# A change to a kernel

A Trainium2 kernel in Tile. Each change is traced through the code before it is run; then its result is given, and at the end why.

## The inputs

The reference program's inputs, by name, type and shape:

~~~text
x: float32 [16, 1024, 256]
adj: int32 [1024, 1024]
L0_gnn_mlp1_w: float32 [256, 512]
L0_gnn_mlp1_b: float32 [512]
L0_gnn_mlp2_w: float32 [512, 256]
L0_gnn_mlp2_b: float32 [256]
L0_gnn_W_fc: float32 [512, 512]
L0_gnn_a_fc: float32 [1024, 1]
L0_gnn_W_hand: float32 [256, 256]
L0_gnn_a_hand: float32 [512, 1]
L1_gnn_W: float32 [256, 256]
L1_gnn_a: float32 [512, 1]
~~~

## The kernel

This version passes the check below. Parts that the changes do not touch are left out, as marked.

~~~python
from contextlib import ExitStack
import concourse.bass as bass
import concourse.tile as tile
from concourse import mybir
from concourse._compat import with_exitstack
from concourse.masks import make_identity
F32 = mybir.dt.float32
BF16 = mybir.dt.bfloat16
I32 = mybir.dt.int32
U8 = mybir.dt.uint8
AF = mybir.ActivationFunctionType
OP = mybir.AluOpType
AX = mybir.AxisListType
PSUM = bass.MemoryType.PSUM
P = 128
HALF = 512
BIG = 1.0e30
EPS = 1e-5
SLOPE_A = 0.2
# ... lines 20 to 25 left out
def fast_path(ctx: ExitStack, tc: tile.TileContext, alarm, x, adj, w1, b1, w2, b2, w_fc, a_fc,
              w_hand, a_hand, w_l1, a_l1, out):
    nc = tc.nc
    NB, N, F = x.shape
    H = w1.shape[1]
    NT = N // P
    FC = F // P
    HC = H // P
    NH = N // HALF
    TH = HALF // P
    R = H + 2
    K = H + 1
    const = ctx.enter_context(tc.tile_pool(name="const", bufs=1))
    big = ctx.enter_context(tc.tile_pool(name="big", bufs=1))
    work = ctx.enter_context(tc.tile_pool(name="work", bufs=2))
    small = ctx.enter_context(tc.tile_pool(name="small", bufs=3))
    psum = ctx.enter_context(tc.tile_pool(name="psum", bufs=1, space=PSUM))
    dram = ctx.enter_context(tc.tile_pool(name="dram", bufs=1, space=bass.MemoryType.DRAM))
    def mm_psum(name):
        return psum.tile([P, HALF], F32, tag="mm", name=name, bufs=4)
    def tr_psum(name):
        return psum.tile([P, HALF], F32, tag="tr", name=name, bufs=2)
    def bc_psum(name):
        return psum.tile([P, NH * HALF], F32, tag="bc", name=name, bufs=1)
# ... lines 50 to 64 left out
    nc.gpsimd.affine_select(out=upto, in_=upto, pattern=[[1, P]], compare_op=OP.is_ge, fill=0.0,
                            base=0, channel_multiplier=-1)
    after = const.tile([P, P], F32, name="after")
# ... lines 68 to 76 left out
    def attention_weight(src, vec, kc, fo, parts, name):
        per = fo // parts
        extra = 2 // parts
        lo = 0 if parts == 2 else extra
# ... lines 81 to 89 left out
    def weight_columns(t, a_bc, kc, fo, parts):
        per = fo // parts
        lo = 0 if parts == 2 else 2
# ... lines 93 to 106 left out
    wfc_sb, wfc_columns = attention_weight(w_fc, a_fc, HC, H, 2, "wfc_sb")
    adj_sb = []
    for lo, n, tag, bufs in ((0, 4, "resT", 2), (4, 2, "onat", 1), (6, 2, "x", 3)):
        if tag == "x":
            x_second = load_x(1, "xn")
        a_t = big.tile([P, n, N], I32, tag=tag, name=f"adj_{lo}", bufs=bufs)
# ... lines 113 to 116 left out
    wh_sb, wh_columns = attention_weight(w_hand, a_hand, FC, F, 1, "wh_sb")
    wl_sb, wl_columns = attention_weight(w_l1, a_l1, FC, F, 1, "wl_sb")
# ... lines 119 to 121 left out
    def less_columns():
# ... lines 123 to 128 left out
    sorted_d = [nc.dram_tensor(f"sorted{k}", [N, R], F32, kind="Internal").ap() for k in range(2)]
    fine_d = [dram.tile([N + 1, 2 * K], F32, name=f"fine{k}") for k in range(2)]
    coarse_d = [dram.tile([P + 1, 2 * K], F32, name=f"coarse{k}") for k in range(2)]
    zero = work.tile([1, K], F32, tag="carry", name="zero", bufs=2)
# ... lines 133 to 141 left out
    def build_masks(t):
        a_t = adj_sb[t]
        valid = work.tile([P, N], BF16, tag="part", name=f"valid_{t}")
        count = small.tile([P, 1], F32, tag="count", name=f"count_{t}")
        nc.vector.tensor_scalar(valid, a_t, 0.0, None, op0=OP.is_gt, op1=OP.add, accum_out=count)
        junk = work.tile([P, N], U8, tag="junk", name=f"low_{t}", bufs=1)
        nc.scalar.activation(junk, a_t, AF.Relu, scale=-1.0, accum_out=wrong[:, 0, t:t + 1])
        nc.vector.tensor_scalar(wrong[:, 1, t:t + 1], count, 0.5, None, op0=OP.is_lt)
        nc.vector.tensor_scalar(valid, valid, wrong[:, 1, t:t + 1], None, op0=OP.max)
        pt = psum.tile([P, NT, P], BF16, tag="tr", name=f"mask_ps_{t}", bufs=2)
# ... lines 152 to 156 left out
    PAIR = 2 * P
    NQ = N // PAIR
    ATT = 8
    def at(lo, hi, steps):
        for i, step in enumerate(steps):
            table.append((lo + (hi - lo) * i / len(steps), len(table), step))
# ... lines 163 to 166 left out
    def cols(t2d, first=0, n=None):
        n = t2d.shape[1] if n is None else n
        return [t2d[:, first + u:first + u + 1] for u in range(n)]
    def row_broadcast(dst, col):
        for u in range(len(col)):
            nc.tensor.transpose(dst[:, u * P:(u + 1) * P], col[u].to_broadcast([P, P]), ident)
    class Norm:
# ... lines 174 to 193 left out
        def turn(self, t):
            h, u = divmod(t, TH)
            if self.hT is None:
                self.hT = big.tile([P, FC, N], F32, tag="hT", name=f"hT{self.name}", bufs=2)
# ... lines 198 to 206 left out
        def stats_steps(self, h):
            return [partial(self.stats, t) for t in tiles(h)] + [partial(self.root, h)]
        def turn_at(self, t0, h, ahead=2.5):
            at(t0 - ahead, t0 - ahead + 1.6, [partial(self.center, t) for t in tiles(h)])
            at(t0, t0 + 0.1, [partial(self.turn, t) for t in tiles(h)])
# ... lines 212 to 215 left out
    class Masked:
# ... lines 217 to 222 left out
        def project(self, t):
# ... lines 224 to 229 left out
            hT = self.get_hT()
# ... lines 231 to 234 left out
        def extremes(self):
            f2 = self.hm[:, :, 1]
            self.ext = small.tile([P, 2], F32, tag="ext", name=f"ext{self.name}")
            nc.vector.tensor_reduce(self.ext[:, 0:1], f2, AX.X, OP.max)
            nc.vector.tensor_reduce(self.ext[:, 1:2], f2, AX.X, OP.min)
        def vectors(self):
            slope = self.slope
            f1, f2 = self.hm[:, :, 0], self.hm[:, :, 1]
            ext_ps = tr_psum(f"extps{self.name}")
            row_broadcast(ext_ps[:, :2 * P], cols(self.ext))
            top = small.tile([P, 4], F32, tag="top", name=f"top{self.name}")
            nc.vector.tensor_reduce(top[:, 0:1], ext_ps[:, :P], AX.X, OP.max)
            nc.vector.tensor_reduce(top[:, 1:2], ext_ps[:, P:2 * P], AX.X, OP.min)
            g = small.tile([P, NT], F32, tag="g", name=f"g{self.name}")
            nc.vector.tensor_scalar(g, f1, top[:, 0:1], 0.0, op0=OP.add, op1=OP.max)
            nc.vector.tensor_scalar(top[:, 2:3], top[:, 0:1], slope - 1.0, None, op0=OP.mult)
            nc.vector.tensor_scalar(top[:, 3:4], top[:, 0:1], -slope, None, op0=OP.mult)
            nc.vector.scalar_tensor_tensor(trouble[:, 1:2], top[:, 0:1], top[:, 1:2],
                                           trouble[:, 1:2], op0=OP.subtract, op1=OP.max)
            self.qwd = qwd = small.tile([P, 3, NT], F32, tag="qwd", name=f"qwd{self.name}")
            nc.scalar.activation(qwd[:, 0, :], g, AF.Exp, scale=slope - 1.0)
            nc.scalar.activation(qwd[:, 1, :], f2, AF.Exp, bias=top[:, 2:3], scale=1.0 - slope)
            nc.scalar.activation(qwd[:, 2, :], f2, AF.Exp, bias=top[:, 3:4], scale=slope)
            nc.vector.tensor_scalar_max(qwd[:, 1, :], qwd[:, 1, :], W_MIN)
            nc.vector.tensor_scalar_max(qwd[:, 2, :], qwd[:, 2, :], D_MIN)
        def row(self):
            rows_ps = bc_psum(f"rowsps{self.name}")
            row_broadcast(rows_ps, cols(self.qwd[:, 0, :]))
            self.rows = work.tile([P, N], F32, tag="rows", name=f"rows{self.name}")
            nc.scalar.copy(self.rows, rows_ps)
        def scale(self, j):
            h = self.hm[:, j, 2:2 + F + self.ONES]
            nc.scalar.activation(h, h, AF.Copy, scale=self.qwd[:, 2, j:j + 1])
        def weight(self, q, j):
            a_t = big.tile([P, PAIR], F32, tag="att", name=f"att{self.name}_{q}_{j}", bufs=ATT)
            nc.vector.scalar_tensor_tensor(a_t, self.rows[:, q * PAIR:(q + 1) * PAIR],
                                           self.qwd[:, 1, j:j + 1],
                                           edge[:, j, q * PAIR:(q + 1) * PAIR], op0=OP.max,
                                           op1=OP.mult)
            self.att[q, j] = a_t
        def product(self, q, j):
            for t in (2 * q, 2 * q + 1):
                if j == 0:
                    self.out[t] = mm_psum(f"o{self.name}_{t}")
                nc.tensor.matmul(self.out[t][:, :F + self.ONES],
                                 lhsT=self.att[q, j][:, (t % 2) * P:(t % 2 + 1) * P],
                                 rhs=self.hm[:, j, 2:2 + F + self.ONES], start=(j == 0),
                                 stop=(j == NT - 1))
    class Gnn0(Masked):
        ONES = 2
        def finish(self, t):
            ps, name = self.out[t], f"{self.name}_{t}"
            rec = small.tile([P, 2], F32, tag="rec2", name=f"rec{name}")
            nc.vector.reciprocal(rec, ps[:, F:F + 2])
            e = work.tile([P, F], F32, tag="e2", name=f"e{name}", bufs=3)
            pos = work.tile([P, F], F32, tag="e1", name=f"pos{name}")
            nc.scalar.activation(e, ps[:, :F], AF.Relu, scale=rec[:, 1:2])
            nc.scalar.activation(pos, ps[:, :F], AF.Relu, scale=rec[:, 0:1])
            self.out[t] = e, pos
        def combine(self, t, o_nat):
            e, pos = self.out[t]
            nc.scalar.activation(e, e, AF.Exp, scale=-1.0)
            nc.scalar.activation(e, e, AF.Exp, bias=neg1)
# ... lines 298 to 300 left out
        def update(self, t, xt):
            nc.vector.scalar_tensor_tensor(xt[:, t, :], self.out[t], 0.0, xt[:, t, :], op0=OP.max,
                                           op1=OP.add)
    class Gnn1(Masked):
        def finish(self, t):
            ps = self.out[t]
            rec = small.tile([P, 1], F32, tag="rec1", name=f"rec{self.name}_{t}")
            nc.vector.reciprocal(rec, ps[:, F:F + 1])
            r = work.tile([P, F], F32, tag="e1", name=f"r{self.name}_{t}")
            nc.scalar.activation(r, ps[:, :F], AF.Relu, scale=rec)
# ... lines 311 to 313 left out
        def store(self, h, xt, b):
            nc.sync.dma_start(out[b, h * HALF:(h + 1) * HALF, :].rearrange("(t p) f -> p t f", p=P),
                              xt[:, h * TH:(h + 1) * TH, :])
    class Dense:
        def __init__(self, b):
            self.b = b
            self.resT = self.h_nat = self.oT = self.o_nat = None
            self.hps = {}
            self.writers, self.readers = [], []
            self.parts = {}
            self.got = {}
            self.dens = {}
        def mlp1(self, h, c, hT):
            if self.resT is None:
                self.resT = big.tile([P, HC, N], F32, tag="resT", name=f"resT_{self.b}", bufs=2)
            ps = mm_psum(f"m1_{self.b}_{h}_{c}")
            for kc in range(FC):
                nc.tensor.matmul(ps, lhsT=w1_sb[:, kc, c * P:(c + 1) * P],
                                 rhs=hT[:, kc, h * HALF:(h + 1) * HALF],
                                 start=(kc == 0), stop=(kc == FC - 1))
            nc.scalar.activation(self.resT[:, c, h * HALF:(h + 1) * HALF], ps, AF.Relu,
                                 bias=b1_sb[:, c:c + 1])
        def project(self, t, g):
            if self.h_nat is None:
                self.h_nat = big.tile([P, NT, 2, F + 1], F32, tag="seq", name=f"hnat_{self.b}",
                                      bufs=2)
                self.fs = small.tile([P, 2, NT], F32, tag="fs", name=f"fs_{self.b}")
            ps = mm_psum(f"h_{self.b}_{t}_{g}")
            for kc in range(HC):
                nc.tensor.matmul(ps[:, :F + 1], lhsT=self.resT[:, kc, t * P:(t + 1) * P],
                                 rhs=wfc_sb[:, kc, g, :], start=(kc == 0), stop=(kc == HC - 1))
            nc.scalar.copy(self.h_nat[:, t, g, :], ps[:, :F + 1])
            if g == 0:
                nc.gpsimd.tensor_copy(self.fs[:, 0, t:t + 1], self.h_nat[:, t, 0, F:])
                nc.gpsimd.memset(self.h_nat[:, t, 0, F:], 1.0)
        def columns(self):
            nc.vector.tensor_copy(self.fs[:, 1, :], self.h_nat[:, :, 1, F])
            self.ext = small.tile([P, 1], F32, tag="extd", name=f"extd_{self.b}")
            nc.vector.tensor_reduce(self.ext, self.fs[:, 1, :], AX.X, OP.max)
        def row(self):
            b, ext = self.b, self.ext
            r2_ps = bc_psum(f"r2ps_{b}")
            row_broadcast(r2_ps, cols(self.fs[:, 1, :]))
            self.r2 = work.tile([P, N], F32, tag="rows", name=f"r2_{b}")
            nc.scalar.copy(self.r2, r2_ps)
            ext_ps = tr_psum(f"extdps_{b}")
            row_broadcast(ext_ps[:, :P], [ext])
            self.top = small.tile([P, 3], F32, tag="topd", name=f"topd_{b}")
            nc.vector.tensor_reduce(self.top[:, 0:1], ext_ps[:, :P], AX.X, OP.max)
            nc.vector.tensor_scalar(self.top[:, 1:2], self.top[:, 0:1], -1.0, None, op0=OP.mult)
            nc.vector.tensor_scalar(self.top[:, 2:3], self.top[:, 0:1], -SLOPE_A, None,
                                    op0=OP.mult)
# ... lines 366 to 368 left out
        def rank(self, t):
            r2, rank = self.r2, self.ranks
            s = self.fs[:, 1, t:t + 1]
            junk = work.tile([P, N], U8, tag="junk", name=f"junk_{self.b}_{t}", bufs=1)
            if t:
                nc.vector.tensor_scalar(junk[:, :t * P], r2[:, :t * P], s, None, op0=OP.is_le,
                                        op1=OP.add, accum_out=rank[:, 0, t:t + 1])
            nc.vector.tensor_scalar(junk[:, t * P:], r2[:, t * P:], s, None, op0=OP.is_lt,
                                    op1=OP.add, accum_out=rank[:, 1, t:t + 1])
            nc.vector.scalar_tensor_tensor(junk[:, t * P:(t + 1) * P], r2[:, t * P:(t + 1) * P], s,
                                           after, op0=OP.is_equal, op1=OP.mult,
                                           accum_out=rank[:, 2, t:t + 1])
            nc.vector.scalar_tensor_tensor(self.place[:, t:t + 1], rank[:, 0, t:t + 1],
                                           rank[:, 1, t:t + 1], rank[:, 2, t:t + 1], op0=OP.add,
                                           op1=OP.add)
        def scatter(self, t):
            made = nc.gpsimd.indirect_dma_start(
                out=sorted_d[self.b % 2],
                out_offset=bass.IndirectOffsetOnAxis(ap=self.place[:, t:t + 1], axis=0),
                in_=self.h_nat[:, t].rearrange("p g f -> p (g f)"), in_offset=None)
            if self.b >= 2:
                for reader in dense[self.b - 2].readers:
                    wait_for(made, reader, "the buffer is read")
            for other in self.writers:
                tc.declare_no_dep(made.ins, other.ins, query=mybir.DependencyQuery.ANY_SYNC,
                                  reason="distinct rows")
            self.writers.append(made)
        def query(self):
            f1 = self.fs[:, 0, :]
            self.q = small.tile([P, NT], F32, tag="qd", name=f"qd_{self.b}")
            nc.vector.tensor_scalar(self.q, f1, self.top[:, 0:1], 0.0, op0=OP.add, op1=OP.max)
            nc.scalar.activation(self.q, self.q, AF.Exp, scale=SLOPE_A - 1.0)
            self.signs = small.tile([P, NT], F32, tag="signs", name=f"signs_{self.b}")
        def sign(self, t):
            junk = work.tile([P, N], mybir.dt.int8, tag="junk2", name=f"junk2_{self.b}_{t}",
                             bufs=1)
            nc.scalar.activation(junk, self.r2, AF.Sign, bias=self.fs[:, 0, t:t + 1],
                                 accum_out=self.signs[:, t:t + 1])
        def count(self):
            self.k = k = small.tile([P, 2, NT], I32, tag="k", name=f"k_{self.b}")
            nc.vector.tensor_scalar(k[:, 0, :], self.signs, -0.5, N / 2, op0=OP.mult, op1=OP.add)
            nc.vector.tensor_scalar(k[:, 1, :], k[:, 0, :], 3, None, op0=OP.arith_shift_right)
        def read_sorted(self):
            self.xs = big.tile([P, NT, R], F32, tag="seq", name=f"xs_{self.b}", bufs=2)
            rows = sorted_d[self.b % 2].rearrange("(p r) f -> p r f", p=P)
            for h in range(2):
                reader = nc.sync.dma_start(self.xs[:, half(h)], rows[:, half(h)])
                for made in self.writers:
                    wait_for(reader, made, "rows of the buffer")
                self.readers.append(reader)
        def sums_begin(self):
            b = self.b
            self.bd = small.tile([P, 2, NT], F32, tag="bd", name=f"bd_{b}")
            self.tt = big.tile([P, NT, K], F32, tag="seq", name=f"tt_{b}", bufs=2)
            self.all_t = work.tile([P, K], F32, tag="part", name=f"all_{b}")
            nc.gpsimd.memset(self.tt[:, 0, :], 0.0)
        def sums_weights(self, h):
            f2 = self.xs[:, half(h), K]
            nc.scalar.activation(self.bd[:, 1, half(h)], f2, AF.Exp, bias=self.top[:, 2:3],
                                 scale=SLOPE_A)
            nc.scalar.activation(self.bd[:, 0, half(h)], f2, AF.Exp, bias=self.top[:, 1:2],
                                 scale=1.0)
        def sum_before(self, r):
            xs, bd, tt = self.xs, self.bd, self.tt
            if r == 0:
                nc.vector.tensor_scalar(tt[:, 1, :], xs[:, 0, :K], bd[:, 1, 0:1], None, op0=OP.mult)
            else:
                nc.vector.scalar_tensor_tensor(tt[:, r + 1, :] if r + 1 < NT else self.all_t,
                                               xs[:, r, :K], bd[:, 1, r:r + 1], tt[:, r, :],
                                               op0=OP.mult, op1=OP.add)
        def write_before(self):
            nc.sync.dma_start(fine_d[self.b % 2][:N, :K].rearrange("(p r) f -> p r f", p=P),
                              self.tt)
        def sum_behind(self, r):
            xs, bd = self.xs, self.bd
            if r == NT - 1:
                nc.vector.tensor_scalar(xs[:, r, :K], xs[:, r, :K], bd[:, 0, r:r + 1], None,
                                        op0=OP.mult)
            else:
                nc.vector.scalar_tensor_tensor(xs[:, r, :K], xs[:, r, :K], bd[:, 0, r:r + 1],
                                               xs[:, r + 1, :K], op0=OP.mult, op1=OP.add)
        def write_behind(self):
            nc.sync.dma_start(fine_d[self.b % 2][:N, K:].rearrange("(p r) f -> p r f", p=P),
                              self.xs[:, :, :K])
        def carry(self, s):
            lhsT, total = ((upto, self.all_t), (after, self.xs[:, 0, :]))[s]
            carry = work.tile([P, K], F32, tag="carry", name=f"carry_{self.b}_{s}", bufs=2)
            for lo, n in ((0, F + 1), (F + 1, F)):
                ps = mm_psum(f"carry_{self.b}_{s}_{lo}")
                nc.tensor.matmul(ps[:, :n], lhsT=lhsT, rhs=total[:, lo:lo + n], start=True,
                                 stop=True)
                nc.scalar.copy(carry[:, lo:lo + n], ps[:, :n])
            coarse = coarse_d[self.b % 2]
            nc.sync.dma_start(coarse[:P, K:] if s else coarse[1:P + 1, :K], carry)
        def gather(self, h, coarse, u):
            if h not in self.got:
                self.got[h] = big.tile([P, TH, 2 * K], F32, tag="seq", name=f"got_{self.b}_{h}",
                                       bufs=2)
            t = h * TH + u
            nc.gpsimd.indirect_dma_start(
                out=self.got[h][:, u, :], out_offset=None,
                in_=(coarse_d if coarse else fine_d)[self.b % 2][:, :],
                in_offset=bass.IndirectOffsetOnAxis(ap=self.k[:, coarse, t:t + 1], axis=0),
                **({"compute_op": OP.add} if coarse else {}))
        def share(self, h):
            got = self.got[h]
            qh = self.q[:, h * TH:(h + 1) * TH]
            den = self.dens[h] = small.tile([P, 2, TH], F32, tag="den", name=f"den_{self.b}_{h}")
            nc.vector.tensor_mul(den[:, 0, :], got[:, :, F], qh)
            nc.vector.tensor_add(den[:, 0, :], den[:, 0, :], got[:, :, K + F])
            nc.vector.reciprocal(den[:, 0, :], den[:, 0, :])
            nc.vector.tensor_mul(den[:, 1, :], den[:, 0, :], qh)
        def mean(self, h, u):
            got, den, name = self.got[h], self.dens[h], f"{self.b}_{h}_{u}"
            part = work.tile([P, K], F32, tag="part", name=f"part_{name}")
            nc.scalar.activation(part, got[:, u, :K], AF.Copy, scale=den[:, 1, u:u + 1])
# ... lines 485 to 490 stand in the diff
            for u in range(TH):
                nc.tensor.transpose(ps[:, u * P:(u + 1) * P], self.hps[h, u][:, lo:lo + P], ident)
            e = work.tile([P, HALF], F32, tag="e2", name=f"e_{self.b}_{h}_{c}", bufs=3)
            nc.vector.tensor_scalar_min(e, ps, 0.0)
            nc.scalar.activation(e, e, AF.Exp)
            nc.scalar.activation(e, e, AF.Exp, bias=neg1)
            self.parts[h, c] = ps, e
        def merge_end(self, h, c):
            ps, e = self.parts.pop((h, c))
            dst = self.resT[:, c, h * HALF:(h + 1) * HALF]
            nc.vector.scalar_tensor_tensor(e, ps, 0.0, e, op0=OP.max, op1=OP.add)
            nc.gpsimd.tensor_add(dst, dst, e)
        def mlp2(self, h, c):
            if self.oT is None:
                self.oT = big.tile([P, FC, N], F32, tag="hT", name=f"oT_{self.b}", bufs=2)
            ps = mm_psum(f"m2_{self.b}_{h}_{c}")
            for kc in range(HC):
                nc.tensor.matmul(ps, lhsT=w2_sb[:, kc, c * P:(c + 1) * P],
                                 rhs=self.resT[:, kc, h * HALF:(h + 1) * HALF],
                                 start=(kc == 0), stop=(kc == HC - 1))
            nc.scalar.activation(self.oT[:, c, h * HALF:(h + 1) * HALF], ps, AF.Relu,
                                 bias=b2_less[:, c:c + 1])
        def natural(self, q):
            if self.o_nat is None:
                self.o_nat = big.tile([P, NT, F], F32, tag="onat", name=f"onat_{self.b}", bufs=1)
            ps = tr_psum(f"on_{self.b}_{q}")
            for u in range(2):
                for c in range(FC):
                    t = 2 * q + u
                    nc.tensor.transpose(ps[:, u * F + c * P:u * F + (c + 1) * P],
                                        self.oT[:, c, t * P:(t + 1) * P], ident)
            nc.scalar.activation(self.o_nat[:, 2 * q:2 * q + 2, :],
                                 ps.rearrange("p (u f) -> p u f", u=2), AF.Identity, bias=neg1)
    PERIOD = 142.0
    BETWEEN = (86.0, 88.3, 90.6, 92.9, 94.7, 96.4, 97.5, 99.5)
    xn = {0: x_first, 1: x_second}
    xs = {}
    norm1, norm2, dense, gnn0, gnn1 = {}, {}, {}, {}, {}
    def load_first(b):
        xn[b] = load_x(b, "xn")
    def load_again(b):
        xs[b] = load_x(b, "x")
    for b in range(NB):
        dense[b] = Dense(b)
        norm1[b] = Norm(lambda b=b: xn[b], b, 0)
        norm2[b] = Norm(lambda b=b: xs[b], b, 1)
        gnn0[b] = Gnn0(lambda b=b: dense[b].oT, wh_sb, SLOPE_A, b, "a")
        gnn1[b] = Gnn1(lambda b=b: norm2[b].hT, wl_sb, SLOPE_B, b, "b")
    def each(f, *ranges):
        out = [()]
        for r in ranges:
            out = [o + (i,) for o in out for i in r]
        return [partial(f, *o) for o in out]
    def first_norm(t0, b):
        n = norm1[b]
        at(t0 - 29.5, t0 - 28.5, n.stats_steps(0))
        at(t0 - 13, t0 - 9, n.stats_steps(1))
        n.turn_at(t0 - 22, 0, 4)
        n.turn_at(t0 + 0.2, 1, 4)
    def first_mlp(t0, b):
        d = dense[b]
        steps = [lambda h=h, c=c: d.mlp1(h, c, norm1[b].hT) for h in range(NH) for c in range(HC)]
        at(t0 + 0.7, t0 + 8, steps[:HC])
        at(t0 + 78.1, t0 + 85, steps[HC:])
    def dense_rows(t0, b):
        for t in range(NT):
            at(t0 + BETWEEN[t], t0 + BETWEEN[t], [partial(dense[b].project, t, 1)])
    def dense_begin(t0, b):
        d = dense[b]
        at(t0 - 38.5, t0 - 38.5, [d.columns])
        at(t0 - 31.5, t0 - 31.5, [d.row])
        at(t0 - 28, t0 - 12, each(d.rank, range(NT)))
        at(t0 - 33, t0 - 30.5, [partial(d.project, t, 0) for t in range(2)])
        at(t0 - 21, t0 - 8, [partial(d.project, t, 0) for t in range(2, NT)])
        scatter_steps.append(d.scatter)
        at(t0 - 18.5, t0 - 4.5, each(scatter_steps[-1], range(NT)))
        at(t0 - 6, t0 - 6, [d.query])
        at(t0 - 4, t0 - 4, [d.read_sorted])
    def dense_sums(t0, b):
        d = dense[b]
        at(t0 - 3, t0 - 3, [d.sums_begin])
        at(t0 + 8.5, t0 + 28, each(d.sign, range(NT)))
        for h in range(2):
            at(t0 + 6.5 + 4 * h, t0 + 6.5 + 4 * h, [partial(d.sums_weights, h)])
            at(t0 + 7.5 + 5 * h, t0 + 12.5 + 5 * h, each(d.sum_before, tiles(h)))
        at(t0 + 18, t0 + 18, [d.write_before])
# ... lines 577 to 595 stand in the diff
        at(t0 + 141.9, t0 + 141.9, [m.extremes])
    def weights(m, q, lo, hi):
        at(lo, hi, each(m.weight, [q], range(NT)))
    def masked_first(t0, b):
        m, n = gnn0[b], norm2[b]
        at(t0 + 1, t0 + 1, [m.vectors])
        at(t0 + 4, t0 + 4, [m.row])
        at(t0 + 4.5, t0 + 10, each(m.scale, range(NT)))
        weights(m, 0, t0 + 5.5, t0 + 10)
        at(t0 + 3, t0 + 3, [partial(load_again, b)])
        at(t0 + 4.5, t0 + 11, each(dense[b].natural, range(NT // 2)))
        at(t0 + 11, t0 + 39, each(m.product, range(NQ), range(NT)))
        for q in range(1, NQ):
            weights(m, q, t0 + 5.5 + 7 * q, t0 + 12 + 7 * q)
        for t in range(NT):
            lo = t0 + 18.2 + 7 * (t // 2) + 0.6 * (t % 2)
            at(lo, lo, [partial(m.finish, t)])
            at(lo + 1.2, lo + 1.2, [lambda t=t: m.combine(t, dense[b].o_nat)])
            at(lo + 5.2, lo + 5.2, [lambda t=t: m.update(t, xs[b])])
            at(lo + 9, lo + 9, [partial(n.stats, t)])
        for h in range(NH):
            at(t0 + 36 + 15 * h, t0 + 36 + 15 * h, [partial(n.root, h)])
    def second_norm(t0, b):
        n, m = norm2[b], gnn1[b]
        n.turn_at(t0 + 53.3, 0)
        n.turn_at(t0 + 67.3, 1)
        at(t0 + 71, t0 + 78, each(m.project, range(NT)))
        at(t0 + 78.5, t0 + 78.5, [m.extremes])
        at(t0 + 82, t0 + 82, [m.vectors])
        at(t0 + 113, t0 + 125, each(m.scale, range(NT)))
    def masked_second(t0, b):
        m = gnn1[b]
        at(t0 + 31.5, t0 + 31.5, [m.row])
        at(t0 + 39, t0 + 67, each(m.product, range(NQ), range(NT)))
        for q in range(NQ):
            weights(m, q, t0 + 33.5 + 7 * q, t0 + 38.9 + 7 * q)
        for t in range(NT):
            lo = t0 + 46.2 + 7 * (t // 2) + 0.6 * (t % 2)
            at(lo, lo, [partial(m.finish, t)])
            at(lo + 1.5, lo + 1.5, [lambda t=t: m.update(t, xs[b])])
        for h in range(NH):
# ... lines 637 to 662 stand in the diff
        base = b * PERIOD
        masked_first(base, b)
        second_norm(base, b)
        masked_second(base + PERIOD, b)
        if b + 1 < NB:
            dense_sums(base, b + 1)
            dense_end(base, b + 1)
        if b + 2 < NB:
            first_mlp(base, b + 2)
            dense_rows(base, b + 2)
            dense_begin(base + PERIOD, b + 2)
        if b + 3 < NB:
            at(base + 73, base + 73, [partial(load_first, b + 3)])
            first_norm(base + PERIOD, b + 3)
    scatters, last = [], None
    engine = mybir.EngineType
    with tc.manual_schedule(engines={engine.PE, engine.DVE, engine.Activation, engine.SP}):
        for _, _, step in sorted(table, key=lambda entry: entry[:2]):
            traced = nc.cur_bb.bb.instructions
            n = len(traced)
            step()
            is_scatter = getattr(step, "func", None) in scatter_steps
            for ins in traced[n:]:
                if ins.engine != engine.Pool:
                    continue
                before = [] if last is None else [last]
                if is_scatter:
                    scatters.append(ins)
                else:
                    before, scatters, last = before + scatters, [], ins
                for other in before:
                    tc.add_manual_dep(ins, other.name,
                                      mybir.DependencyInfo(mybir.DependencyClass.NoSync,
                                                           mybir.DependencyReason.DATA),
                                      reason="order of GpSimd")
    nc.vector.tensor_reduce(trouble[:, 0:1], wrong.rearrange("p s t -> p (s t)"), AX.X, OP.max)
    nc.vector.tensor_scalar(trouble[:, 0:1], trouble[:, 0:1], 0.0, None, op0=OP.is_gt)
    nc.vector.tensor_scalar(trouble[:, 1:2], trouble[:, 1:2], SPREAD, None, op0=OP.is_gt)
    nc.vector.tensor_max(trouble[:, 0:1], trouble[:, 0:1], trouble[:, 1:2])
    all_ps = tr_psum("all_ps")
    row_broadcast(all_ps[:, :P], [trouble[:, 0:1]])
    nc.vector.tensor_reduce(trouble[:, 1:2], all_ps[:, :P], AX.X, OP.max)
    nc.vector.tensor_copy(alarm, trouble[0:1, 1:2])
@with_exitstack
def general_path(ctx: ExitStack, tc: tile.TileContext, x, adj, w1, b1, w2, b2, w_fc, a_fc,
                  w_hand, a_hand, w_l1, a_l1, out):
    nc = tc.nc
    NB, N, F = x.shape
    H = w1.shape[1]
    NT = N // P
    FC = F // P
    HC = H // P
    NH = N // HALF
    TH = HALF // P
    const = ctx.enter_context(tc.tile_pool(name="const", bufs=1))
    big = ctx.enter_context(tc.tile_pool(name="big", bufs=1))
    work = ctx.enter_context(tc.tile_pool(name="work", bufs=2))
    small = ctx.enter_context(tc.tile_pool(name="small", bufs=3))
    psum = ctx.enter_context(tc.tile_pool(name="psum", bufs=1, space=PSUM))
    def mm_psum(name):
        return psum.tile([P, HALF], F32, tag="mm", name=name, bufs=4)
    def tr_psum(name):
        return psum.tile([P, HALF], F32, tag="tr", name=name, bufs=2)
    def bc_psum(name):
        return psum.tile([P, NH, HALF], F32, tag="bc", name=name, bufs=1)
    def load_x(b):
        xt = big.tile([P, NT, F], F32, tag="x", name=f"x_{b}", bufs=2)
# ... lines 730 to 744 left out
    b1_sb = const.tile([P, HC], F32, name="b1_sb")
# ... lines 746 to 750 left out
    def attention_weight(src, vec, kc, fo, parts, first, name):
        per = fo // parts
        t = const.tile([P, kc, parts, per + first], F32, name=name)
        for g in range(parts):
# ... lines 755 to 757 left out
        a_bc = big.tile([P, 2, fo], F32, tag="hnat", name=name + "_a", bufs=1)
        nc.sync.dma_start(a_bc.rearrange("p s f -> p (s f)"), broadcast_rows(vec, 2 * fo))
        for s in range(2):
            col = t[:, :, s, 0] if parts == 2 else t[:, :, 0, s]
            for c in range(kc):
                acc = small.tile([P, 2], F32, tag="wacc", name="wacc")
                for g in range(parts):
                    junk = work.tile([P, HALF], F32, tag="w", name="wjunk")
                    nc.vector.scalar_tensor_tensor(
                        junk[:, :per], t[:, c, g, first:], 1.0,
                        a_bc[:, s, g * per:(g + 1) * per], op0=OP.mult, op1=OP.mult,
                        accum_out=acc[:, g:g + 1])
                if parts == 2:
# ... lines 771 to 774 left out
    wfc_sb = attention_weight(w_fc, a_fc, HC, H, 2, 1, "wfc_sb")
    w2_sb = const.tile([P, HC, F], F32, name="w2_sb")
# ... lines 777 to 779 left out
    valid = [const.tile([P, NT, N], U8, name=f"valid{k}") for k in range(2)]
    masked = [const.tile([P, NT, N], U8, name=f"masked{k}") for k in range(2)]
    empty = [const.tile([P, NT], F32, name=f"empty{k}") for k in range(2)]
    def build_masks(t):
        for h in range(NH):
            a_t = work.tile([P, HALF], I32, tag="w", name="adj_t")
            nc.sync.dma_start(a_t, adj[t * P:(t + 1) * P, h * HALF:(h + 1) * HALF])
            for k, cmp in enumerate((OP.is_gt, OP.not_equal)):
                nc.vector.tensor_scalar(valid[k][:, t, h * HALF:(h + 1) * HALF], a_t, 0.0, None,
                                        op0=cmp)
        for k in range(2):
            some = small.tile([P, 1], F32, tag="some", name="some")
            nc.vector.tensor_reduce(some, valid[k][:, t, :], AX.X, OP.max)
            nc.vector.tensor_scalar(empty[k][:, t:t + 1], some, 1.0, BIG, op0=OP.subtract,
                                    op1=OP.mult)
            miss = work.tile([P, N], BF16, tag="e1", name="miss")
            nc.vector.tensor_scalar(miss, valid[k][:, t, :], 0.0, some, op0=OP.is_equal,
                                    op1=OP.mult)
            pt = psum.tile([P, NT, P], BF16, tag="tr", name="mask_ps", bufs=2)
# ... lines 799 to 801 left out
    def norm_transpose(xt, b, which):
# ... lines 803 to 810 left out
        hT = big.tile([P, FC, N], F32, tag="hT", name=f"hT{which}_{b}", bufs=2)
        for h in range(NH):
            ps = [tr_psum(f"nt{which}_{b}_{h}_{c}") for c in range(FC)]
            for u in range(TH):
                t = h * TH + u
                hn = work.tile([P, F], F32, tag="hn", name=f"hn{which}_{b}_{t}")
                nc.vector.tensor_scalar(hn, xt[:, t, :], mv[:, t, 0:1], rstd[:, t:t + 1],
                                        op0=OP.subtract, op1=OP.mult)
                for c in range(FC):
                    nc.tensor.transpose(ps[c][:, u * P:(u + 1) * P], hn[:, c * P:(c + 1) * P], ident)
            for c in range(FC):
                nc.scalar.activation(hT[:, c, h * HALF:(h + 1) * HALF], ps[c], AF.Relu)
        return hT
    def row_broadcast(dst, col):
        for u in range(len(col)):
            nc.tensor.transpose(dst[:, u * P:(u + 1) * P], col[u].to_broadcast([P, P]), ident)
    def cols(t2d, first=0, n=None):
        n = t2d.shape[1] if n is None else n
        return [t2d[:, first + u:first + u + 1] for u in range(n)]
    def dense_attention(h_nat, b, resT):
        f1, f2 = h_nat[:, :, 0, 0], h_nat[:, :, 1, 0]
        r2 = bc_psum(f"r2d_{b}")
        row_broadcast(r2.rearrange("p a n -> p (a n)"),
                      [h_nat[:, t, 1, 0:1] for t in range(NT)])
        top = small.tile([P, 3], F32, tag="top", name=f"top_{b}")
        nc.vector.tensor_reduce(top[:, 0:1], r2.rearrange("p a n -> p (a n)"), AX.X, OP.max)
        nc.vector.tensor_scalar(top[:, 1:2], top[:, 0:1], -1.0, None, op0=OP.mult)
        nc.vector.tensor_scalar(top[:, 2:3], top[:, 0:1], -SLOPE_A, None, op0=OP.mult)
        bd = small.tile([P, 2, NT], F32, tag="bd", name=f"bd_{b}")
        nc.scalar.activation(bd[:, 0, :], f2, AF.Exp, bias=top[:, 1:2], scale=1.0)
        nc.scalar.activation(bd[:, 1, :], f2, AF.Exp, bias=top[:, 2:3], scale=SLOPE_A)
        s = small.tile([P, NT], F32, tag="s", name=f"s_{b}")
        nc.vector.tensor_scalar(s, f1, top[:, 0:1], None, op0=OP.add)
        m = small.tile([P, NT], F32, tag="m", name=f"m_{b}")
        nc.vector.scalar_tensor_tensor(m, s, SLOPE_A, s, op0=OP.mult, op1=OP.max)
        ac = small.tile([P, 2, NT], F32, tag="ac", name=f"ac_{b}")
        nc.vector.tensor_sub(ac[:, 0, :], s, m)
        nc.vector.scalar_tensor_tensor(ac[:, 1, :], s, SLOPE_A, m, op0=OP.mult, op1=OP.subtract)
        nc.scalar.activation(ac, ac, AF.Exp)
        for h in range(NH):
            rows_ps = bc_psum(f"rows_{b}_{h}")
            row_broadcast(rows_ps[:, 0, :], cols(ac[:, 0, :], h * TH, TH))
            row_broadcast(rows_ps[:, 1, :], cols(ac[:, 1, :], h * TH, TH))
            rows = work.tile([P, 2, HALF], F32, tag="rows", name=f"rowsd_{b}_{h}")
            nc.scalar.copy(rows, rows_ps)
            att = []
            part = work.tile([P, HALF], F32, tag="part", name=f"part_{b}_{h}", bufs=1)
            for j in range(NT):
                w = work.tile([P, HALF], F32, tag="w", name=f"wd_{b}_{h}_{j}")
                nc.scalar.activation(w, rows[:, 1, :], AF.Copy, scale=bd[:, 1, j:j + 1])
                a_t = big.tile([P, HALF], F32, tag="att", name=f"attd_{b}_{h}_{j}", bufs=16)
                nc.vector.scalar_tensor_tensor(a_t, rows[:, 0, :], bd[:, 0, j:j + 1], w,
                                               op0=OP.mult, op1=OP.max)
                if j == 1:
                    nc.vector.tensor_add(part, att[0], a_t)
# ... lines 866 to 869 left out
            def products(c):
                accs[c] = mm_psum(f"acc_{b}_{h}_{c}")
                lo = 1 + (c % 2) * P
# ... lines 873 to 880 left out
            rec = small.tile([P, TH], F32, tag="rec", name=f"rec_{b}_{h}")
# ... lines 882 to 886 left out
            for c in range(HC):
# ... lines 888 to 890 left out
                hp = work.tile([P, HALF], F32, tag="e1", name=f"hp_{b}_{h}_{c}")
# ... lines 892 to 898 left out
    def project(hT, w_sb, kc, name):
# ... lines 900 to 908 left out
    def masked_attention(hm, k, slope, name, finish):
        f1, f2 = hm[:, :, 0], hm[:, :, 1]
# ... lines 911 to 917 left out
        nc.scalar.activation(g, r2f, AF.Identity, bias=lift[:, 1:2])
# ... lines 919 to 933 left out
        for h in range(NH):
# ... lines 935 to 937 left out
            rows = work.tile([P, 2, HALF], F32, tag="rows", name=f"rows_{name}_{h}")
            nc.scalar.copy(rows, rows_ps)
            att = []
            for j in range(NT):
                w = work.tile([P, HALF], F32, tag="w", name=f"w_{name}_{h}_{j}")
                nc.scalar.activation(w, rows[:, 1, :], AF.Identity, bias=sf2[:, j:j + 1])
                a_t = big.tile([P, HALF], F32, tag="att", name=f"att_{name}_{h}_{j}", bufs=16)
                nc.vector.scalar_tensor_tensor(a_t, rows[:, 0, :], hm[:, j, 1:2], w, op0=OP.add,
                                               op1=OP.max)
                nc.vector.scalar_tensor_tensor(a_t, masked[k][:, j, h * HALF:(h + 1) * HALF], -BIG,
                                               a_t, op0=OP.mult, op1=OP.min)
# ... lines 949 to 956 left out
    def mlp1(hT, b):
        resT = big.tile([P, HC, N], F32, tag="resT", name=f"resT_{b}", bufs=1)
        for h in range(NH):
            for c in range(HC):
                ps = mm_psum(f"m1_{b}_{h}_{c}")
                for kc in range(FC):
                    nc.tensor.matmul(ps, lhsT=w1_sb[:, kc, c * P:(c + 1) * P],
                                     rhs=hT[:, kc, h * HALF:(h + 1) * HALF],
                                     start=(kc == 0), stop=(kc == FC - 1))
                nc.scalar.activation(resT[:, c, h * HALF:(h + 1) * HALF], ps, AF.Relu,
                                     bias=b1_sb[:, c:c + 1])
        return resT
    def fc_tile(b):
        return big.tile([P, NT, 2, F + 1], F32, tag="hnat", name=f"hnat_{b}", bufs=1)
# ... lines 971 to 978 left out
    def mlp2(resT, b):
        oT = big.tile([P, FC, N], F32, tag="hT", name=f"oT_{b}", bufs=2)
        for h in range(NH):
            for c in range(FC):
# ... lines 983 to 987 left out
                nc.scalar.activation(oT[:, c, h * HALF:(h + 1) * HALF], ps, AF.Relu,
                                     bias=b2_sb[:, c:c + 1])
# ... lines 990 to 1001 left out
    def finish_gnn0(xt, o_nat, b):
        def finish(t, ps):
            rec = small.tile([P, 1], F32, tag="rec1", name=f"rec0_{b}_{t}")
# ... lines 1005 to 1015 left out
    def finish_gnn1(xt, b):
        def finish(t, ps):
            rec = small.tile([P, 1], F32, tag="rec1", name=f"rec1_{b}_{t}")
# ... lines 1019 to 1028 left out
    h_nat = fc_tile(0)
    project_fc(resT, h_nat, 0, range(NT))
    for b in range(NB):
# ... lines 1032 to 1042 left out
        if more:
            h_nat = fc_tile(b + 1)
# ... lines 1045 to 1049 left out
def two_layer_gat(tc, *args):
    nc = tc.nc
    with tc.tile_pool(name="alarm", bufs=1) as pool:
# ... lines 1053 to 1075 left out
~~~

## The check

Each version is built for the chip and then run in the instruction-level simulator with its race detector on. The run must end, and the outputs must be finite and agree with the reference within bounds. A version can fail by a data race, a semaphore race, a deadlock, NaN or inf, wrong values, a read of memory that it has not written, or a refusal by the build. The simulator fills memory that was never written with NaN and refuses most reads of bytes that still belong to an earlier tile. Tile gives a tile its slot at its first write; tiles of one tag take their slots in the order in which the code first writes them, while other ready work may be reordered; a deadlock over slots is found when the kernel is built.

## Change 1, to the kernel above

~~~diff
--- before.py
+++ after.py
@@ -485,6 +485,46 @@
             hp = self.hps[h, u] = work.tile([P, K], F32, tag="hp", name=f"hp_{name}", bufs=TH)
             nc.vector.scalar_tensor_tensor(hp, got[:, u, K:], den[:, 0, u:u + 1], part,
                                            op0=OP.mult, op1=OP.add)
+        def vectors(self):
+            b, f1, f2 = self.b, self.fs[:, 0, :], self.fs[:, 1, :]
+            ext_ps = tr_psum(f"extdps_{b}")
+            row_broadcast(ext_ps[:, :P], [self.ext])
+            top = small.tile([P, 3], F32, tag="topd", name=f"topd_{b}")
+            nc.vector.tensor_reduce(top[:, 0:1], ext_ps[:, :P], AX.X, OP.max)
+            nc.vector.tensor_scalar(top[:, 1:2], top[:, 0:1], -1.0, None, op0=OP.mult)
+            nc.vector.tensor_scalar(top[:, 2:3], top[:, 0:1], -SLOPE_A, None, op0=OP.mult)
+            self.q = small.tile([P, NT], F32, tag="qd", name=f"qd_{b}")
+            nc.vector.tensor_scalar(self.q, f1, top[:, 0:1], 0.0, op0=OP.add, op1=OP.max)
+            nc.scalar.activation(self.q, self.q, AF.Exp, scale=SLOPE_A - 1.0)
+            self.bd = small.tile([P, 2, NT], F32, tag="bd", name=f"bd_{b}")
+            nc.scalar.activation(self.bd[:, 0, :], f2, AF.Exp, bias=top[:, 1:2])
+            nc.scalar.activation(self.bd[:, 1, :], f2, AF.Exp, bias=top[:, 2:3], scale=SLOPE_A)
+        def query_row(self):
+            q_ps = bc_psum(f"qps_{self.b}")
+            row_broadcast(q_ps, cols(self.q))
+            self.rows = work.tile([P, N], F32, tag="rows", name=f"rowsd_{self.b}")
+            nc.scalar.copy(self.rows, q_ps)
+        def weight(self, q, j):
+            a_t = self.got[q, j] = big.tile([P, PAIR], F32, tag="att",
+                                            name=f"attd_{self.b}_{q}_{j}", bufs=ATT)
+            nc.vector.tensor_scalar(a_t, self.rows[:, q * PAIR:(q + 1) * PAIR],
+                                    self.bd[:, 1, j:j + 1], self.bd[:, 0, j:j + 1],
+                                    op0=OP.mult, op1=OP.max)
+        def product(self, t, j):
+            for g in range(2):
+                if j == 0:
+                    self.parts[t, g] = mm_psum(f"od_{self.b}_{t}_{g}")
+                nc.tensor.matmul(self.parts[t, g][:, :F + 1],
+                                 lhsT=self.got[t // 2, j][:, (t % 2) * P:(t % 2 + 1) * P],
+                                 rhs=self.h_nat[:, j, g, :], start=(j == 0), stop=(j == NT - 1))
+        def product_mean(self, t):
+            a, b = self.parts[t, 0], self.parts[t, 1]
+            rec = small.tile([P, 1], F32, tag="rec1", name=f"recd_{self.b}_{t}")
+            nc.vector.reciprocal(rec, a[:, F:F + 1])
+            hp = self.hps[divmod(t, TH)] = work.tile([P, K], F32, tag="hp",
+                                                     name=f"hpd_{self.b}_{t}", bufs=TH)
+            nc.scalar.activation(hp[:, :F + 1], a[:, :F + 1], AF.Copy, scale=rec)
+            nc.vector.tensor_scalar(hp[:, F + 1:], b[:, :F], rec, None, op0=OP.mult)
         def merge(self, h, c):
             ps = tr_psum(f"hpT_{self.b}_{h}_{c}")
             lo = c * P + (c >= HC // 2)
@@ -577,19 +617,24 @@
         at(t0 + 18, t0 + 32, each(d.sum_behind, range(NT - 1, -1, -1)))
         at(t0 + 32, t0 + 32, [d.write_behind])
         at(t0 + 33, t0 + 33, [d.count])
-        at(t0 + 49, t0 + 49, each(d.carry, range(2)))
+        at(t0 + 50.5, t0 + 50.5, each(d.carry, range(2)))
     def dense_end(t0, b):
-        d, m = dense[b], gnn0[b]
+        d = dense[b]
         for h in range(NH):
             at(t0 + 48 + 4 * h, t0 + 52 + 4 * h, each(d.gather, [h], [0], range(TH)))
             at(t0 + 58 + 7 * h, t0 + 65 + 7 * h, each(d.gather, [h], [1], range(TH)))
-            lo = t0 + 78 + 6 * h
+            lo = t0 + 78 + 13.4 * h
             at(lo, lo, [partial(d.share, h)])
             lo = t0 + 78.2 + 14 * h
             at(lo, lo + 1.5, each(d.mean, [h], range(TH)))
-            lo = t0 + 85 + 13.2 * h
-            at(lo, lo + 9.2, each(d.merge, [h], range(HC)))
-            at(lo + 2.5, lo + 11.7, each(d.merge_end, [h], range(HC)))
+        for h in range(NH):
+            merges(t0 + 85 + 13.2 * h, d, h)
+        second_mlp(t0, b)
+    def merges(lo, d, h):
+        at(lo, lo + 9.2, each(d.merge, [h], range(HC)))
+        at(lo + 2.5, lo + 11.7, each(d.merge_end, [h], range(HC)))
+    def second_mlp(t0, b):
+        d, m = dense[b], gnn0[b]
         for i, lo in enumerate((102.5, 104.8, 113, 116.5)):
             at(t0 + lo, t0 + lo, [partial(d.mlp2, i // FC, i % FC)])
         at(t0 + 135, t0 + 142, each(m.project, range(NT)))
@@ -637,26 +682,39 @@
             at(t0 + 56 + 14 * h, t0 + 56 + 14 * h, [lambda h=h: m.store(h, xs[b], b)])
     base = -1 * PERIOD
     n, d = norm1[0], dense[0]
-    at(base - 80, base - 76, n.stats_steps(0) + n.stats_steps(1))
-    n.turn_at(base - 73, 0, 2)
-    n.turn_at(base - 72.5, 1, 2)
-    at(base - 72, base - 72, [wfc_columns])
-    at(base - 72, base - 57, [lambda h=h, c=c: d.mlp1(h, c, norm1[0].hT)
-                              for h in range(NH) for c in range(HC)])
-    at(base - 63.5, base - 44, each(build_masks, range(NT)))
-    at(base - 57, base - 43, each(d.project, range(NT), [1]))
-    at(base - 43.5, base - 43.5, [wh_columns, wl_columns])
-    at(base - 28, base - 28, [less_columns])
-    dense_begin(base, 0)
+    at(base - 29, base - 25, n.stats_steps(0) + n.stats_steps(1))
+    n.turn_at(base - 22, 0, 2)
+    n.turn_at(base - 21.5, 1, 2)
+    at(base - 21, base - 21, [wfc_columns])
+    at(base - 21, base - 6, [lambda h=h, c=c: d.mlp1(h, c, norm1[0].hT)
+                             for h in range(NH) for c in range(HC)])
+    at(base - 12.5, base + 7, each(build_masks, range(NT)))
+    at(base - 6, base + 8, each(d.project, range(NT), [1]))
+    at(base + 8, base + 22, each(d.project, range(NT), [0]))
+    at(base + 12, base + 12, [d.columns])
+    at(base + 12, base + 12, [wh_columns, wl_columns])
     n = norm1[1]
-    at(base - 11, base - 7, n.stats_steps(0) + n.stats_steps(1))
-    n.turn_at(base - 3, 0, 2)
-    n.turn_at(base - 2.5, 1, 2)
-    first_mlp(base, 1)
-    dense_sums(base, 0)
-    dense_end(base, 0)
-    at(base + 10, base + 10, [partial(load_first, 2)])
-    dense_rows(base, 1)
+    at(base + 14, base + 20, n.stats_steps(0) + n.stats_steps(1))
+    n.turn_at(base + 23, 0, 2)
+    n.turn_at(base + 23.5, 1, 2)
+    steps = [lambda h=h, c=c: dense[1].mlp1(h, c, norm1[1].hT)
+             for h in range(NH) for c in range(HC)]
+    at(base + 24, base + 38, steps)
+    at(base + 25, base + 25, [d.vectors])
+    at(base + 28, base + 28, [d.query_row])
+    at(base + 39, base + 39, [less_columns])
+    for t in range(NT):
+        lo = base + 40 + 7.1 * t
+        at(lo, lo + 7, each(d.product, [t], range(NT)))
+        at(lo + 8.2, lo + 8.2, [partial(d.product_mean, t)])
+    for q in range(NQ):
+        lo = base + 33 + 14.2 * q
+        at(lo, lo + 6, each(d.weight, [q], range(NT)))
+    merges(base + 76, d, 0)
+    merges(base + 99.2, d, 1)
+    second_mlp(base, 0)
+    at(base + 30, base + 30, [partial(load_first, 2)])
+    at(base + 97, base + 110, each(dense[1].project, range(NT), [1]))
     first_norm(base + PERIOD, 2)
     dense_begin(base + PERIOD, 1)
     for b in range(NB):
~~~

### Trace

1. Hunks, in order.
   - New `Dense.vectors`: "tr" PSUM, small tags "topd", "qd", "bd".
   - New `query_row`: "bc" PSUM, work tag "rows".
   - New `weight`: big tag "att", 8 buffers. New `product`: "mm" PSUM, 4 buffers, reads `self.h_nat`.
   - New `product_mean`: small tag "rec1", work tag "hp" with `bufs=TH`.
   - `dense_sums`: `carry` moves from 49 to 50.5.
   - `dense_end`: second `share` at 91.4; merges and `mlp2` split into `merges` and `second_mlp`.
   - Prologue: batch 0 takes the direct products; `dense_begin(base, 0)`, `dense_sums(base, 0)` and `dense_end(base, 0)` go; batch 1's MLP and `project(t, 1)` get new times.

2. Sizes. `K = H + 1`, and an `h_nat` row of 2(F+1) goes into R = H+2, so H = 2F. `natural` puts 2F columns in a 512-wide bank; with P = 128 this fits F = 256, H = 512, HC = 4, FC = 2. N = 1024 from `NT` = 8 and eight `BETWEEN` entries, so NH = 2 and TH = 4.

3. Does removing batch 0's scatter leave a dangling wait? `scatter` for b = 2 loops over `dense[0].readers`, which is now an empty list. Batch 0 never writes or reads `sorted_d[0]`, so nothing is left unordered. `scatter_steps` is still appended by `dense_begin` for b = 1.

4. Operands of `vectors`. `self.ext` comes from `columns`, at base+12, while `vectors` runs at base+25. `project` g = 1 for batch 0 runs at base-6 to base+8 (last start 6.25), before `columns`. `project` g = 0 starts at base+8 and last at 20.25, so `fs[:, 0, :]` is complete before 25. The GpSimd copy and memset there touch SBUF only. The reads close on those times.

5. Arithmetic. The new weight is max(q·bd1, bd0), using two fp32 [P,1] scalars, which share a dtype as the VectorE skill page requires. The mask is not needed in the dense layer. The denominator is column F of group 0, set to 1.0 by `memset(self.h_nat[:, t, 0, F:], 1.0)`. `hp` takes `a[:, :F+1]` and then `b[:, :F]`: F+1+F = K columns, all written. Each product starts with `start=(j == 0)` in its own bank, so no group clears another's written bits.

6. "att" slots. `weight(0, j)` runs at 33+0.75j and fills 8 slots. `weight(1, j)` runs at 47.2+0.75j and takes the slot of `attd_0_0_j`, last read by `product(1, j)` at 47.1+0.875j. For j = 7 that is 52.45 against 53.225: the writer is traced before the last reader. Is this a cycle? `product(1, 7)` needs only `attd_0_0_7`, `h_nat` and banks od_1, which are the third and fourth "mm" slots. None waits for a later VectorE step, so PE advances and the slot is freed.

7. "mm" slots. `product(2, 0)` at 54.2 needs od_0's pair, released by `product_mean(0)` at 48.2. That step stands behind `weight(1, 1)` at 47.95 on VectorE, which needs `product(1, 1)` at 47.975, before 54.2 on PE. No cycle.

8. Dictionary keys. `product` stores `parts[t, g]`, and `merge` stores `parts[h, c]`. `merge(0, 0)` at 76 and `merge(1, 0)` at 99.2 come long after `product_mean(0)` and `product_mean(1)` popped nothing but had read their entries. No collision matters.

9. "hp" slots. `product_mean(t)` runs at 48.2+7.1t: 48.2, 55.3, 62.4, 69.5, 76.6, 83.7, 90.8, 97.9. The tag has 4 buffers. t = 0..3 fill them, and t = 4 (at 76.6) must take the slot of `hpd_0_0`. Who reads `hpd_0_0` last? `merge(0, c)` transposes `self.hps[h, u]` for all u, for every c. `merges(base + 76, d, 0)` places c = 0..3 at 76, 78.3, 80.6, 82.9. So the slot is freed only by the transposes of `merge(0, 3)`, while its next writer is traced before `merge(0, 1)`.

10. Can those merges run while `product_mean(4)` is blocked? ScalarE and VectorE are both in `manual_schedule(engines=...)`, so both follow the traced order. On ScalarE, `nc.scalar.activation(hp[:, :F + 1], ...)` of t = 4 stands at 76.6, and on VectorE `nc.vector.tensor_scalar(hp[:, F + 1:], ...)` stands there too. On PE, `merge(0, 1)` takes the second "tr" bank (`bufs=2`) and its transposes run. `merge(0, 2)` needs the bank of `merge(0, 0)`, whose last reader is `merge_end(0, 0)`: `scalar_tensor_tensor(e, ps, 0.0, e, ...)` on VectorE at 78.5. That is behind the blocked `hp` write at 76.6.

11. The ring is closed: `hp` write of t = 4 waits for transposes of `merge(0, 2)` and `merge(0, 3)`; `merge(0, 2)` waits for a "tr" bank; the bank waits for `merge_end(0, 0)`; that waits in VectorE order behind the `hp` write. By contrast, the sorted path has `merge(0, 3)` at 85+6.9 = 91.9 and `mean(1, 0)` at 92.2, so the slot is free before its next writer. ScalarE and VectorE keep the traced order under `manual_schedule`, so neither engine passes the blocked write.

12. Batch 1 rows. `at(base + 97, base + 110, each(dense[1].project, range(NT), [1]))` gives 97, 98.6, 100.25, 101.9, 103.5, 105.1, 106.75, 108.4. `dense_begin(base + PERIOD, 1)` puts `columns` at base+142-38.5 = base+103.5. It copies `self.h_nat[:, :, 1, F]` for all eight tiles. On the tie at 103.5, t = 4 was entered in the table first, but t = 5, 6, 7 come afterwards. `columns` therefore reads three elements per partition that nobody has written under `hnat_1`. This is a second fault, met only when the program is run.

13. "seq" slots: `hnat_0`, last read by `product(7, 7)` near 95.8, and `hnat_1` from 97. `xs_1` at 138 takes the first slot after its release. No cycle here. Moving `carry` to 50.5 keeps it before the coarse gathers at 58; its inputs end at 32.

14. Weighing. Two faults are present. The slot ring over "hp" and "tr" depends only on traced order and would be found while the kernel is built. The early `columns` read would need a run to show. The ring comes first, so the forecast is a deadlock over slots, with the unwritten read as the runner-up should the builder order the engines more loosely.

Verdict before the run: it deadlocks (chance of passing: 3 in 100).

### Result

The version deadlocked.

~~~text
DeadlockException: Deadlock detected!
Tile hpd_0_4_903 (needed by I-905, InstTensorScalarPtr from kernel.py::527) is waiting for a slot of tag 'hp' of pool 'work' (bufs=4); all of that tag's slots are held by hpd_0_0_770, hpd_0_1_805, hpd_0_2_832, hpd_0_3_867.
Tile hpT_0_0_2_935 (needed by I-936, InstMatmult from kernel.py::532) is waiting for a slot of tag 'tr' of pool 'psum' (bufs=2); all of that tag's slots are held by hpT_0_0_0_888, hpT_0_0_1_914.
If the tiles on a line above must be live at the same time, raise bufs= for their tag or give some of them another tag.
  line 1130, in kernel: with tile.TileContext(nc) as tc:
~~~

## Trying a fix

Steps 9 to 11 found this ring: `hpd_0_4_903` with I-905 is the fifth `hp` write, and `hpT_0_0_2_935` with I-936 is `merge(0, 2)`. Step 12 names the second fault. Half 0's merges must precede `product_mean(4)`; batch 1's rows must precede `columns`.

~~~diff
--- before.py
+++ after.py
@@ -711,9 +711,9 @@
         lo = base + 33 + 14.2 * q
         at(lo, lo + 6, each(d.weight, [q], range(NT)))
-    merges(base + 76, d, 0)
+    merges(base + 69.6, d, 0)
     merges(base + 99.2, d, 1)
     second_mlp(base, 0)
     at(base + 30, base + 30, [partial(load_first, 2)])
-    at(base + 97, base + 110, each(dense[1].project, range(NT), [1]))
+    at(base + 97, base + 103, each(dense[1].project, range(NT), [1]))
     first_norm(base + PERIOD, 2)
     dense_begin(base + PERIOD, 1)
~~~

Merges of half 0 now stand at 69.6, 71.9, 74.2 and 76.5, after `product_mean(3)` at 69.5 and before `product_mean(4)` at 76.6; `merge_end(0, 1)` at 74.4 frees the bank for `merge(0, 3)`. The last row projection moves to 102.25, before 103.5. The remaining risk is the 0.1 margins and code after the old deadlock, which the build never reached. Chance of passing: 85 in 100.

The patched version passed the check.

The pass confirms the two retimings together; neither was tested alone, so the early `columns` read is recounted rather than run, and the patched version was not run on a chip. The patch cures the ring and keeps the direct products; it gives up the later merge and projection times. For half 0 "must precede" is too strict: the ring already opens when `merge_end(0, 0)` and `merge_end(0, 1)` stand before `product_mean(4)` on VectorE, since they free the banks that `merge(0, 2)` and `merge(0, 3)` need. A larger `bufs` for "hp" in both `mean` and `product_mean` is another cure, not tried here, if SBUF has room.

## Why change 1 failed

The rule comes from the code and the message: the engines under `manual_schedule` keep the order of the time table, and a tile waits at its first write for a slot of its tag. The last reader of the tile held there must therefore not wait, itself or through a step ahead of it on its engine, for a slot or a result that only a step behind that write gives. Before the change, the shared `merge` lines were protected by `merge(0, 3)` at 91.9 standing before `mean(1, 0)` at 92.2.

On a chip. The build stops while the instructions are being ordered, so no program exists and nothing reaches a chip.

The trace in hindsight. Steps 9 to 11 decided it, and the message bears out both waits and their holders. The second fault, in step 12, holds on recount, but no run showed it: the build of change 1 stopped first, and the patched version starts its last `dense[1].project(t, 1)` at 102.25, before `columns` at 103.5. That the build got as far as `hpd_0_4` shows that the earlier "att" and "mm" reuses of steps 6 and 7 made no ring.

To carry over. When a new producer of a tag with fixed bufs is put into a hand-timed, in-order schedule, set the time of each write that reuses a slot against the last reader of the tile held there. If the reader stands later, check that neither it nor a step ahead of it on its engine needs a slot or a result that only a step behind the blocked write can give.
